# A change to a kernel

A Trainium2 kernel in Tile for eight cores. Each change is traced through the code before it is run; then its result is given, and at the end why.

## The inputs

From the reference program:

~~~python
kernel_name = 'mk_seq_postln_d1_jaxref_r8_e8b795'
~~~

The reference program's inputs, by name, type and shape, before any split over the cores:

~~~text
L0_attn_x: bfloat16 [4, 1024, 128]
L0_attn_Wqa: bfloat16 [128, 64]
L0_attn_Wqb: bfloat16 [64, 128]
L0_attn_Wkva: bfloat16 [128, 32]
L0_attn_Wkvb: bfloat16 [32, 64]
L0_attn_Wout: bfloat16 [128, 128]
L0_attn_bout: bfloat16 [128]
L0_ffn_Wqkv: bfloat16 [6, 128, 3072]
L0_ffn_q_scale: bfloat16 [6, 64]
L0_ffn_k_scale: bfloat16 [6, 64]
L0_ffn_Wo: bfloat16 [6, 1024, 128]
L0_ffn_ln_g: bfloat16 [6, 128]
L0_ffn_ln_b: bfloat16 [6, 128]
L0_ffn_W1: bfloat16 [6, 128, 682]
L0_ffn_b1: bfloat16 [6, 682]
L0_ffn_W2: bfloat16 [6, 341, 128]
L0_ffn_b2: bfloat16 [6, 128]
~~~

## The kernel

This version passes the check below. Parts that the changes do not touch are left out, as marked.

~~~python
import numpy as np
import ml_dtypes
import concourse.bass as bass
from concourse import mybir
bf = mybir.dt.bfloat16
f32 = mybir.dt.float32
AF = mybir.ActivationFunctionType
ALU = mybir.AluOpType
AX = mybir.AxisListType
PSUM = bass.MemoryType.PSUM
NEG = -30000.0
DEPTH = 6
# ... lines 13 to 19 left out
def _bf(a):
    return np.ascontiguousarray(np.asarray(a, np.float32).astype(ml_dtypes.bfloat16))
def _tables():
    t = {}
    t["ident"] = _bf(np.eye(128))
    t["identf"] = np.eye(128).astype(np.float32)
    cen = np.eye(128) - 1.0 / 128
    t["cen"] = _bf(cen)
    t["cenf"] = cen.astype(np.float32)
    t["mean"] = _bf(np.full((128, 128), 1.0 / 128))
    j = np.arange(32)
    inv = 1.0 / 10000.0 ** (2 * j / 64.0)
    base = (2 * j + 0.4 * 64) / (1.4 * 64)
    def rot(theta, sc=1.0):
        m = np.zeros((128, 128))
        for hp in range(2):
            a = 64 * hp + j
            b = a + 32
            m[a, a] = np.cos(theta) * sc
            m[b, a] = -np.sin(theta) * sc
# ... lines 40 to 51 stand in the diff
    own = np.where(jj <= ii, 0.0, NEG)
    prv = np.where(jj >= ii, 0.0, NEG)
# ... lines 54 to 60 stand in the diff
    hs = np.zeros((128, 2))
# ... lines 62 to 71 stand in the diff
    s = np.zeros((80, 1024))
    for r in range(80):
        c[r] = np.cos(fr[:, (r % 8) // 2])
        s[r] = np.sin(fr[:, (r % 8) // 2])
    t["ropec"] = _bf(c)
    t["ropes"] = _bf(s)
    fl = np.zeros((2, 128, 1), np.float32)
# ... lines 79 to 81 left out
def kernel(tc, ins, outs):
    nc = tc.nc
    T = {k: nc.inline_tensor(v, name="tab_" + k) for k, v in _tables().items()}
# ... lines 85 to 90 left out
    with ExitStack() as st:
        cp = st.enter_context(tc.tile_pool(name="const", bufs=1))
        wp = st.enter_context(tc.tile_pool(name="work", bufs=2))
        sp = st.enter_context(tc.tile_pool(name="state", bufs=1))
        lp_ = st.enter_context(tc.tile_pool(name="layer", bufs=2))
        pbig = st.enter_context(tc.tile_pool(name="pbig", bufs=3, space=PSUM))
        psml = st.enter_context(tc.tile_pool(name="psml", bufs=2, space=PSUM))
        def big(shape=(128, 1024), dt=f32):
            return pbig.tile(list(shape), dt, tag="big", name="big")
        def small(shape, dt=f32):
            return psml.tile(list(shape), dt, tag="small", name="small")
        def ctile(name, shape, dt=bf, src=None, eng=None):
            t = cp.tile(list(shape), dt, name=name)
            if src is not None:
                (eng or nc.sync).dma_start(out=t[:], in_=src)
            return t
        xB = wp.tile([128, 8, 128], bf, tag="VY", name="xB", bufs=4)
        nc.sync.dma_start(out=xB[:], in_=X[0].rearrange("(c p) d -> p c d", p=128))
        ident = ctile("ident", (128, 128), src=T["ident"][:, :], eng=nc.scalar)
# ... lines 110 to 115 left out
        ropec = wp.tile([80, 1024], bf, tag="V", name="ropec", bufs=4)
        nc.sync.dma_start(out=ropec[:], in_=T["ropec"][:, :])
        ropes = wp.tile([80, 1024], bf, tag="V", name="ropes", bufs=4)
        nc.scalar.dma_start(out=ropes[:], in_=T["ropes"][:, :])
        causal = ctile("causal", (128, 128), src=T["causal"][:, :])
        Wout = ctile("Wout", (64, 128), src=ins["L0_attn_Wout"][:, :], eng=nc.scalar)
        prow = cp.tile([31, 128], bf, name="prow")
# ... lines 123 to 125 left out
        for i, nm in ((18, "L0_ffn_q_scale"), (24, "L0_ffn_k_scale")):
            nc.scalar.dma_start(out=prow[i : i + 6, 0:64], in_=ins[nm][:, :])
            nc.scalar.dma_start(out=prow[i : i + 6, 64:128], in_=ins[nm][:, :])
        nc.sync.dma_start(out=prow[30:31, :], in_=ins["L0_attn_bout"][:].unsqueeze(0))
        qsb = cp.tile([128, 12, 64], bf, name="qsb")
        nc.scalar.dma_start(out=qsb[:, 0:6, :], in_=ins["L0_ffn_q_scale"][:, :].unsqueeze(0).to_broadcast([128, 6, 64]))
        nc.scalar.dma_start(out=qsb[:, 6:12, :], in_=ins["L0_ffn_k_scale"][:, :].unsqueeze(0).to_broadcast([128, 6, 64]))
        cenf = ctile("cenf", (128, 128), f32, src=T["cenf"][:, :])
        identf = ctile("identf", (128, 128), f32, src=T["identf"][:, :])
# ... lines 135 to 141 stand in the diff
        flag = cp.tile([128, 1], f32, name="flag")
        nc.sync.dma_start(out=flag[:], in_=T["flag"][bass.ds(half, 1)].rearrange("o p f -> (o p) f"))
# ... lines 144 to 152 stand in the diff
            w1 = lp_.tile([128, 6, 128], bf, tag="W1", name="W1")
            w2 = lp_.tile([128, 3, 128], bf, tag="W2", name="W2")
            Wl[l], Wol[l], W1l[l], W2l[l] = w, wo, w1, w2
            W1g[l] = lp_.tile([128, 6, 128], bf, tag="W1g", name="W1g")
# ... lines 157 to 180 left out
        recf = [sp.tile([128, 8, 128], bf, name=f"recf{s}") for s in range(4)]
        allrec = recy + rech + recp + recf
        cc = st.enter_context(
            tc.collective(replica_groups=[list(range(8))], shared_outs=[r[:] for r in allrec], sems=len(allrec))
        )
        semof = {id(r): cc.sems[i] for i, r in enumerate(allrec)}
        def bcast(rec, src):
            if len(rec.shape) == 4:
                cc.remote_dma_broadcast_einops(rec[:], src, remote_sem=semof[id(rec)], repeat="R p a f -> S p R a f")
            else:
                cc.remote_dma_broadcast_einops(rec[:], src, remote_sem=semof[id(rec)], repeat="R p f -> S p R f")
            cc.wait_inc(semof[id(rec)], 16, acquire=[rec[:]])
        ppsum = small((128, 31), bf)
        nc.tensor.transpose(ppsum[:], prow[:], ident[0:31, 0:31])
        pc = cp.tile([128, 31], f32, name="pc")
        nc.vector.tensor_copy(pc[:], ppsum[:])
# ... lines 197 to 203 stand in the diff
        clampsmall(pc[:, 18:30], 12)
        clampsmall(qsb[:].rearrange("p a b -> p (a b)"), 768)
        nw = cp.tile([128, 12], f32, name="nw")
        nc.vector.tensor_tensor(nw[:], pc[:, 18:30], pc[:, 18:30], ALU.mult)
        nc.vector.reciprocal(nw[:], nw[:])
        nsel = cp.tile([128, 12, 2], bf, name="nsel")
        for hp in range(2):
# ... lines 211 to 217 stand in the diff
            W = Wl[l]
            for i, o in ((l, 0), (6 + l, 1024)):
                v = W[:, o : o + 1024].rearrange("p (h d) -> p h d", d=64)
                nc.gpsimd.tensor_tensor(v, v, qsb[:, i, :].unsqueeze(1).to_broadcast([128, 16, 64]), ALU.mult)
            bp = small((128, 6))
            for i in range(6):
                nc.tensor.matmul(bp[:, i : i + 1], W1l[l][:, i, :], pcb[:, 6 + l : 7 + l], start=True, stop=True)
            bs = wp.tile([128, 6], bf, tag="bs", name="bs")
            nc.vector.tensor_copy(bs[:], bp[:])
            bt = small((6, 128), bf)
            nc.tensor.transpose(bt[:], bs[:], ident[:])
            nc.vector.tensor_tensor(biasT[:, l, :], bt[:], b1r[:, l, :], ALU.add)
            nc.gpsimd.tensor_scalar(
                W1g[l][:].rearrange("p a b -> p (a b)"), W1l[l][:].rearrange("p a b -> p (a b)"), pc[:, l : l + 1], None, ALU.mult
            )
        WQ = cp.tile([96, 80], bf, name="WQ")
# ... lines 234 to 245 left out
        xT = cp.tile([128, 8, 128], bf, name="xT")
        xp = big((128, 8, 128), bf)
        for c in range(8):
            nc.tensor.transpose(xp[:, c, :], xB[:, c, :], ident[:])
        nc.vector.tensor_copy(xT[:], xp[:])
        xTf = xT[:].rearrange("p a b -> p (a b)")
        ap_ = big((96, 1024))
        for i in range(2):
            nc.tensor.matmul(ap_[:, 512 * i : 512 * i + 512], WA[:], xTf[:, 512 * i : 512 * i + 512], start=True, stop=True)
        AT = wp.tile([96, 1024], bf, tag="VY", name="AT", bufs=4)
        nc.scalar.activation(AT[:], ap_[:], AF.Copy)
        qkp = big((80, 1024))
        qkr = big((80, 1024))
        for i in range(2):
            nc.tensor.matmul(qkp[:, 512 * i : 512 * i + 512], WQ[:], AT[:, 512 * i : 512 * i + 512], start=True, stop=True)
# ... lines 261 to 277 stand in the diff
        for c in range(8):
            nc.tensor.matmul(vps[:, c, :], AT[64:96, 128 * c : 128 * c + 128], WV[64:96, :], start=True, stop=True)
# ... lines 280 to 286 stand in the diff
                for kc in range(c + 1):
                    S = big((128, 2, 4, 128))
                    diag = kc == c
                    if diag:
                        for g in range(2):
                            nc.tensor.matmul(
                                S[:, g], ident[:], causal[:].unsqueeze(1).to_broadcast([128, 4, 128]),
                                start=True, stop=False, skip_group_check=True,
                            )
# ... lines 296 to 302 stand in the diff
                    PT = wp.tile([128, 8, 128], bf, tag="PT2", name="PT1", bufs=3)
                    nc.scalar.activation(
                        PT[:].rearrange("p a b -> p (a b)"), S[:].rearrange("p g a b -> p (g a b)"), AF.Exp, scale=8.0**-0.5
                    )
                    for h in range(8):
                        nc.tensor.matmul(
                            O[:, h, :], PT[:, h, :], Vx[:, kc, h // 4, :],
                            start=(kc == 0 and h == 0), stop=(kc == c), skip_group_check=True,
                        )
                nc.vector.reciprocal(linv1[:, c, :], O[:, :, 8])
                at = wp.tile([128, 64], bf, tag="at1", name="at1")
                nc.vector.tensor_tensor(
                    at[:].rearrange("p (h d) -> p h d", d=8), O[:, :, 0:8],
                    linv1[:, c, :].unsqueeze(2).to_broadcast([128, 8, 8]), ALU.mult,
                )
                atp = small((64, 128), bf)
                nc.tensor.transpose(atp[:], at[:], ident[:])
                ats = wp.tile([64, 128], bf, tag="ats1", name="ats1")
                nc.vector.tensor_copy(ats[:], atp[:])
                yp = small((128, 128))
# ... lines 323 to 345 stand in the diff
            b = recy[s][:, bass.ds(pair + 1, 1), bass.ds(half, 1), :].rearrange("p a b f -> p (a b f)")
            nc.vector.tensor_tensor(y[:], a, b, ALU.add)
            z = wp.tile([128, 128], f32, tag="z1", name="z1")
            xo = xT[:, bass.ds(half * 4 + s, 1), :].rearrange("p a f -> p (a f)")
# ... lines 350 to 359 stand in the diff
        xms = {}
        I32 = mybir.dt.int32
        def nosync(ins, prev):
            tc.add_manual_dep(
# ... lines 364 to 402 stand in the diff
                for hp in range(2):
                    i1 = i0 + 2 * t + hp
                    nc.tensor.transpose(
                        rp[64 * hp : 64 * hp + 64, t, :], rb[:, i1 : i1 + 1].to_broadcast([n, 64]), ident[0:n, 0:n],
                        tile_position=(0, 64 * hp),
                    )
            return rp
        P = {}
        def g_halo(l):
            W = Wl[l]
            hx = wp.tile([128, 48], bf, tag="hx", name="hx", bufs=1)
            hsrc = rech[l][:, bass.ds(pair, 1), :].rearrange("p a f -> p (a f)")
            nc.vector.tensor_scalar(hx[:], hsrc, flag[:, 0:1], None, ALU.mult)
            nc.gpsimd.tensor_copy(xs_cur[0][64:128, 0:1], hx[64:128, 32:33])
            ps = small((128, 8, 32))
            for t in range(8):
                nc.tensor.matmul(ps[:, t, :], W[:, 1024 + 128 * t : 1152 + 128 * t], hx[:, 0:32], start=True, stop=True)
            k1 = wp.tile([128, 8, 32], bf, tag="hk1", name="hk1", bufs=1)
            nc.scalar.activation(k1[:], ps[:], AF.Copy)
# ... lines 422 to 430 stand in the diff
                    vh[:, 512 * i : 512 * i + 512], hx[:, 0:32], W[:, 2048 + 512 * i : 2560 + 512 * i], start=True, stop=True
# ... lines 432 to 651 stand in the diff
            nc.gpsimd.tensor_tensor(r[:], v2[:], mhalf[:, 0:1], ALU.pow)
            ob = wp.tile([128, 128], bf, tag="ob", name="ob")
            nc.vector.tensor_scalar(ob[:], zc[:], r[:, 0:1], None, ALU.mult)
# ... lines 655 to 663 stand in the diff
        def steps(mk, times):
            box = []
            def run():
                if not box:
                    box.append(mk())
                next(box[0], None)
# ... lines 670 to 684 stand in the diff
~~~

## The check

Each version is built for the chip and then run in the instruction-level simulator with its race detector on. The run must end, and the outputs must be finite and agree with the reference within bounds. A version can fail by a data race, a semaphore race, a deadlock, NaN or inf, wrong values, a read of memory that it has not written, or a refusal by the build. The simulator fills memory that was never written with NaN and refuses most reads of bytes that still belong to an earlier tile. Tile gives a tile its slot at its first write; tiles of one tag take their slots in the order in which the code first writes them, while other ready work may be reordered; a deadlock over slots is found when the kernel is built.

## Change 1, to the kernel above

~~~diff
--- before.py
+++ after.py
@@ -40,12 +40,12 @@
             m[b, b] = np.cos(theta) * sc
             m[a, b] = np.sin(theta) * sc
         return m
-    R = np.zeros((128, 64, 128))
-    for p in range(64):
+    R = np.zeros((128, 32, 128))
+    for p in range(32):
         R[:, p, :] = rot(inv * p)
     t["R"] = _bf(R)
-    t["M"] = _bf(rot(-64.0 * inv, base**4))
-    p = np.arange(64)
+    t["M"] = _bf(rot(-32.0 * inv, base**2))
+    p = np.arange(32)
     b4 = np.tile(base, 4)[:, None]
     t["sqk"] = np.stack([b4 ** (p / 16.0), b4 ** (-p / 16.0)], 1).astype(np.float32)
     jj, ii = np.meshgrid(np.arange(32), np.arange(32), indexing="ij")
@@ -54,7 +54,7 @@
     col = np.concatenate([prv, own, prv, own], 0)
     m = np.concatenate([col, col], 1)
     m0 = m.copy()
-    m0[0:32, 32:64] = NEG
+    m0[0:32, 0:32] = NEG
     t["mask2"] = _bf(np.stack([m0, m]))
     kk, qq = np.meshgrid(np.arange(128), np.arange(128), indexing="ij")
     t["causal"] = _bf(np.where(kk <= qq, 0.0, NEG))
@@ -62,10 +62,10 @@
     hs[:64, 0] = 1
     hs[64:, 1] = 1
     t["hsel"] = hs.astype(np.float32)
-    oh = np.zeros((6, 6, 128))
+    oh = np.zeros((6, 6, 256))
     for i in range(6):
         oh[i, i] = 1
-    t["onehot"] = _bf(oh.reshape(6, 768))
+    t["onehot"] = _bf(oh.reshape(6, 1536))
     invf = 1.0 / 10000.0 ** (np.arange(0, 8, 2) / 8.0)
     fr = np.outer(np.arange(1024), invf)
     c = np.zeros((80, 1024))
@@ -135,7 +135,7 @@
         cen = ctile("cen", (128, 128), src=T["cen"][:, :])
         meanm = ctile("meanm", (128, 128), src=T["mean"][:, :])
         hsel = ctile("hsel", (128, 2), f32, src=T["hsel"][:, :])
-        onehot = ctile("onehot", (6, 768), src=T["onehot"][:, :])
+        onehot = ctile("onehot", (6, 1536), src=T["onehot"][:, :])
         mask = ctile("mask", (128, 64), src=T["mask2"][1])
         mask0 = cp.tile([128, 64], bf, name="mask0")
         nc.sync.dma_start(out=mask0[:], in_=T["mask2"][bass.ds(half, 1)].rearrange("o p f -> (o p) f"))
@@ -144,9 +144,9 @@
         Wl, Wol, W1l, W1g, W2l = {}, {}, {}, {}, {}
         b1r = cp.tile([6, DEPTH, 128], bf, name="b1r")
         nc.gpsimd.memset(b1r[:], 0.0)
-        R = ctile("R", (128, 64, 128))
+        R = ctile("R", (128, 32, 128))
         M = ctile("M", (128, 128))
-        sqk = ctile("sqk", (128, 2, 64), f32)
+        sqk = ctile("sqk", (128, 2, 32), f32)
         def load_layer(l):
             w = lp_.tile([128, 3072], bf, tag="Wqkv", name="Wqkv")
             wo = lp_.tile([128, 8, 128], bf, tag="Wo", name="Wo")
@@ -197,7 +197,7 @@
         pcb = cp.tile([128, 31], bf, name="pcb")
         nc.vector.tensor_copy(pcb[:], ppsum[:])
         def clampsmall(t, n):
-            m = wp.tile([128, 768], f32, tag="qn", name="clm")
+            m = wp.tile([128, 768], f32, tag="sq", name="clm", bufs=1)
             nc.vector.tensor_tensor(m[:, :n], t, t, ALU.mult)
             nc.vector.tensor_scalar(m[:, :n], m[:, :n], 1e-30, 1e-15, ALU.is_lt, ALU.mult)
             nc.vector.tensor_tensor(t, t, m[:, :n], ALU.add)
@@ -211,7 +211,7 @@
             nc.vector.tensor_scalar(nsel[:, :, hp], nw[:], hsel[:, hp : hp + 1], None, ALU.mult)
         mhalf = cp.tile([128, 128], f32, name="mhalf")
         nc.gpsimd.memset(mhalf[:], -0.5)
-        ones = cp.tile([128, 1], bf, name="ones")
+        ones = cp.tile([128, 64], bf, name="ones")
         nc.gpsimd.memset(ones[:], 1.0)
         biasT = cp.tile([6, DEPTH, 128], bf, name="biasT")
         def prep_layer(l):
@@ -261,17 +261,16 @@
             nc.tensor.matmul(qkr[:, 512 * i : 512 * i + 512], WR[:], AT[:, 512 * i : 512 * i + 512], start=True, stop=True)
         t1 = wp.tile([80, 1024], bf, tag="V", name="t1", bufs=4)
         t2 = wp.tile([80, 1024], bf, tag="VY", name="t2", bufs=4)
-        qk = wp.tile([80, 1024], bf, tag="osb", name="qk", bufs=3)
+        qk = wp.tile([80, 1024], bf, tag="aT", name="qk")
         nc.vector.tensor_tensor(t1[:], qkp[:], ropec[:], ALU.mult)
         nc.vector.tensor_tensor(t2[:], qkr[:], ropes[:], ALU.mult)
         nc.vector.tensor_tensor(qk[:], t1[:], t2[:], ALU.add)
-        KZ2 = [wp.tile([64, 2, 1024], bf, tag="qkr", name=f"KZ{i}", bufs=4) for i in range(2)]
-        for i in range(2):
-            nc.gpsimd.memset(KZ2[i][:], 0.0)
+        KZ = wp.tile([64, 4, 1024], bf, tag="QK1", name="KZ")
+        nc.gpsimd.memset(KZ[:], 0.0)
         for g in range(2):
             for a in range(4):
                 r = 32 * g + 8 * a
-                (nc.sync if a % 2 else nc.scalar).dma_start(out=KZ2[a // 2][r : r + 8, a % 2, :], in_=qk[64 + 8 * g : 72 + 8 * g, :])
+                (nc.sync if a % 2 else nc.scalar).dma_start(out=KZ[r : r + 8, a, :], in_=qk[64 + 8 * g : 72 + 8 * g, :])
         Vx = cp.tile([128, 8, 2, 9], bf, name="Vx")
         nc.vector.memset(Vx[:], 1.0)
         vps = small((128, 8, 16))
@@ -280,7 +279,7 @@
         nc.vector.tensor_copy(Vx[:, :, :, 0:8], vps[:].rearrange("p c (g d) -> p c g d", g=2))
         linv1 = sp.tile([128, 8, 8], f32, name="linv1")
         ymsg = [sp.tile([128, 2, 128], bf, name=f"ymsg{s}") for s in range(4)]
-        for s in (3, 0, 1, 2):
+        for s in (2, 3, 0, 1):
             for hf in range(2):
                 c = s + 4 * hf
                 O = small((128, 8, 9))
@@ -296,7 +295,7 @@
                     for a in range(4):
                         for g in range(2):
                             nc.tensor.matmul(
-                                S[:, g, a, :], KZ2[a // 2][32 * g : 32 * g + 32, a % 2, 128 * kc : 128 * kc + 128],
+                                S[:, g, a, :], KZ[32 * g : 32 * g + 32, a, 128 * kc : 128 * kc + 128],
                                 qk[32 * g : 32 * g + 32, 128 * c : 128 * c + 128],
                                 start=not diag, stop=True, skip_group_check=True,
                             )
@@ -323,23 +322,26 @@
                 nc.tensor.matmul(yp[:], Wout[:], ats[:], start=True, stop=True)
                 nc.vector.tensor_copy(ymsg[s][:, hf, :], yp[:])
             bcast(recy[s], ymsg[s][:])
-            if s == 3:
+            if s == 2:
                 prep_layer(0)
-        def layernorm(out_ap, xc):
-            xcs = wp.tile([128, 128], f32, tag="xcs", name="xcs")
-            nc.scalar.activation(xcs[:], xc[:], AF.Copy)
-            sq = wp.tile([128, 128], bf, tag="fsq", name="fsq")
-            nc.scalar.activation(sq[:], xc[:], AF.Square)
-            vp = small((128, 1))
-            nc.tensor.matmul(vp[:], sq[:], meanm[:, 0:1], start=True, stop=True)
-            v = wp.tile([128, 1], f32, tag="rv", name="rv")
-            nc.vector.tensor_scalar(v[:], vp[:], 1e-5, None, ALU.add)
-            r = wp.tile([128, 1], f32, tag="rr", name="rr")
-            nc.gpsimd.tensor_tensor(r[:], v[:], mhalf[:, 0:1], ALU.pow)
-            rB = small((128, 128))
-            nc.tensor.transpose(rB[:], r[:].to_broadcast([128, 128]), identf[:])
-            nc.vector.tensor_tensor(out_ap, xcs[:], rB[:], ALU.mult)
-        x1 = [sp.tile([128, 128], f32, name=f"x1_{s}") for s in range(4)]
+        def layernorm(out_ap, xc, m):
+            n = 128 * m
+            xcs = wp.tile([128, 256], f32, tag="xcs", name="xcs")
+            nc.scalar.activation(xcs[:, :n], xc[:], AF.Copy)
+            sq = wp.tile([128, 256], bf, tag="fsq", name="fsq")
+            nc.scalar.activation(sq[:, :n], xc[:], AF.Square)
+            vp = small((128, m))
+            for i in range(m):
+                nc.tensor.matmul(vp[:, i : i + 1], sq[:, 128 * i : 128 * i + 128], meanm[:, 0:1], start=True, stop=True)
+            v = wp.tile([128, 2], f32, tag="rv", name="rv")
+            nc.vector.tensor_scalar(v[:, :m], vp[:], 1e-5, None, ALU.add)
+            r = wp.tile([128, 2], f32, tag="rr", name="rr")
+            nc.gpsimd.tensor_tensor(r[:, :m], v[:, :m], mhalf[:, 0:m], ALU.pow)
+            rB = small((128, n))
+            for i in range(m):
+                nc.tensor.transpose(rB[:, 128 * i : 128 * i + 128], r[:, i : i + 1].to_broadcast([128, 128]), identf[:])
+            nc.vector.tensor_tensor(out_ap, xcs[:, :n], rB[:], ALU.mult)
+        x1 = [sp.tile([128, 256], f32, name=f"x1_{u}") for u in range(2)]
         def first_ln(s):
             y = wp.tile([128, 128], f32, tag="y1", name="y1")
             a = recy[s][:, bass.ds(pair, 1), bass.ds(half, 1), :].rearrange("p a b f -> p (a b f)")
@@ -350,10 +352,10 @@
             nc.vector.scalar_tensor_tensor(z[:], y[:], pc[:, 30:31], xo, ALU.add, ALU.add)
             zc = small((128, 128))
             nc.tensor.matmul(zc[:], cenf[:], z[:], start=True, stop=True)
-            layernorm(x1[s][:], zc)
+            layernorm(x1[s // 2][:, 128 * (s % 2) : 128 * (s % 2) + 128], zc, 1)
         def make_xs(x, xs):
-            nc.gpsimd.tensor_copy(xs[0:64, 0:128], x[0:64, :])
-            nc.gpsimd.tensor_copy(xs[64:128, 1:129], x[64:128, :])
+            nc.gpsimd.tensor_copy(xs[0:64, 0:256], x[0:64, :])
+            nc.gpsimd.tensor_copy(xs[64:128, 1:257], x[64:128, :])
         xs_cur = {}
         xs2 = {}
         xcur = list(x1)
@@ -364,39 +366,37 @@
                 ins.ins, prev.ins.name,
                 mybir.DependencyInfo(mybir.DependencyClass.NoSync, mybir.DependencyReason.DATA), reason="table order",
             )
-        def layer_input(l, s):
-            xs = wp.tile([128, 129], bf, tag=f"xsa{s}", name=f"xsa{s}", bufs=2)
-            make_xs(xcur[s], xs)
-            xs_cur[s] = xs
-            if s == 3:
-                nc.gpsimd.memset(xs[0:64, 128:129], 0.0)
+        def layer_input(l, u):
+            xs = wp.tile([128, 257], bf, tag=f"xsa{u}", name=f"xsa{u}", bufs=2)
+            make_xs(xcur[u], xs)
+            xs_cur[u] = xs
+            if u == 1:
+                nc.gpsimd.memset(xs[0:64, 256:257], 0.0)
                 m = wp.tile([128, 48], bf, tag="hmsg", name="hmsg", bufs=2)
                 nc.gpsimd.memset(m[:], 0.0)
-                nc.gpsimd.tensor_copy(m[:, 0:33], xs[:, 96:129])
+                nc.gpsimd.tensor_copy(m[:, 0:33], xs[:, 224:257])
                 bcast(rech[l], m[:])
-        linv2 = sp.tile([128, DEPTH * 4, 16], bf, name="linv2")
-        def rsqrt_norm(n2, n, c0):
-            nv = wp.tile([n, 32], f32, tag=f"nv{n}", name="nv")
-            x = nv[:, c0:32]
-            nc.vector.tensor_scalar(x, n2[:, c0:32], 1e-24, None, ALU.max)
-            it = wp.tile([n, 32], I32, tag=f"it{n}", name="it")
-            nc.vector.tensor_scalar(it[:, c0:32], x.bitcast(I32), 1, -1, ALU.logical_shift_right, ALU.bitwise_xor)
-            iy = wp.tile([n, 32], I32, tag=f"iy{n}", name="iy")
-            nc.vector.tensor_scalar(iy[:, c0:32], it[:, c0:32], 1.0, float(0x5F3759E0), ALU.mult, ALU.add)
-            y = iy[:, c0:32].bitcast(f32)
-            h = wp.tile([n, 32], f32, tag=f"nh{n}", name="nh")
-            t = wp.tile([n, 32], f32, tag=f"nt{n}", name="nt")
-            hh, tt = h[:, c0:32], t[:, c0:32]
+        lsum = sp.tile([128, DEPTH * 4], f32, name="lsum")
+        rmax = sp.tile([128, 1024], bf, name="rmax")
+        nc.gpsimd.memset(rmax[:], 0.0)
+        def rsqrt_norm(n2, n, w):
+            def tl(nm, dt):
+                return wp.tile([n, w], dt, tag=f"{nm}{n}", name=nm)
+            x = tl("nv", f32)[:]
+            nc.vector.tensor_scalar(x, n2, 1e-24, None, ALU.max)
+            it = tl("it", I32)[:]
+            nc.vector.tensor_scalar(it, x.bitcast(I32), 1, -1, ALU.logical_shift_right, ALU.bitwise_xor)
+            iy = tl("iy", I32)[:]
+            nc.vector.tensor_scalar(iy, it, 1.0, float(0x5F3759E0), ALU.mult, ALU.add)
+            y = iy.bitcast(f32)
+            hh, tt = tl("nh", f32)[:], tl("nt", f32)[:]
             nc.vector.tensor_tensor(hh, y, y, ALU.mult)
             nc.vector.tensor_tensor(hh, hh, x, ALU.mult)
             nc.vector.tensor_scalar(tt, hh, 0.375, -1.25, ALU.mult, ALU.add)
             nc.vector.tensor_tensor(tt, tt, hh, ALU.mult)
-            rb = wp.tile([n, 32], bf, tag=f"rb{n}", name="rb")
-            nc.vector.scalar_tensor_tensor(rb[:, c0:32], tt, 1.875, y, ALU.add, ALU.mult)
+            rb = tl("rb", bf)
+            nc.vector.scalar_tensor_tensor(rb[:], tt, 1.875, y, ALU.add, ALU.mult)
             return rb
-        def norm_weights(n2, sq, i0, pi):
-            for t in range(8):
-                nc.tensor.matmul(n2[:, i0 + 2 * t : i0 + 2 * t + 2], sq[:, t, :], nsel[:, pi, :], start=True, stop=True)
         def bcast_norm(rb, i0, n):
             rp = small((128, 8, n), bf)
             for t in range(8):
@@ -422,9 +422,10 @@
             sq = wp.tile([128, 8, 32], bf, tag="hsq", name="hsq", bufs=1)
             nc.gpsimd.tensor_tensor(sq[:], k1[:], k1[:], ALU.mult)
             yield
-            n2 = small((32, 32))
-            norm_weights(n2, sq, 16, 6 + l)
-            rb = rsqrt_norm(n2, 32, 16)
+            n2 = small((32, 16))
+            for t in range(8):
+                nc.tensor.matmul(n2[:, 2 * t : 2 * t + 2], sq[:, t, :], nsel[:, 6 + l, :], start=True, stop=True)
+            rb = rsqrt_norm(n2[:], 32, 16)
             vh = big((32, 1024))
             for i in range(2):
                 nc.tensor.matmul(
@@ -432,220 +433,228 @@
                 )
             nc.scalar.activation(P["VY", 0][0:32, :], vh[:], AF.Copy)
             yield
-            rp = bcast_norm(rb, 16, 32)
-            kn = wp.tile([128, 8, 32], bf, tag="hkn", name="hkn", bufs=1)
-            nc.vector.tensor_tensor(kn[:], k1[:], rp[:], ALU.mult)
+            rp = bcast_norm(rb, 0, 32)
+            nc.vector.tensor_tensor(k1[:], k1[:], rp[:], ALU.mult)
             ps = small((128, 32, 8))
             for i in range(32):
-                nc.tensor.matmul(ps[:, i, :], R[:, 32 + i, :], kn[:, :, i], start=True, stop=True, skip_group_check=True)
+                nc.tensor.matmul(ps[:, i, :], R[:, i, :], k1[:, :, i], start=True, stop=True, skip_group_check=True)
             kh = wp.tile([128, 8, 32], bf, tag="kh", name="kh", bufs=1)
             nc.vector.tensor_tensor(
-                kh[:], ps[:].rearrange("p i t -> p t i"), sqk[:, 1, 32:64].unsqueeze(1).to_broadcast([128, 8, 32]), ALU.mult
+                kh[:], ps[:].rearrange("p i t -> p t i"), sqk[:, 1, :].unsqueeze(1).to_broadcast([128, 8, 32]), ALU.mult
             )
             yield
             kp = small((128, 8, 32))
             nc.tensor.matmul(kp[:], M[:], kh[:], start=True, stop=True)
-            kpv = wp.tile([128, 8, 32], bf, tag="kpvh", name="kpvh", bufs=1)
-            nc.scalar.activation(kpv[:], kp[:], AF.Copy)
-            P["kold", 0] = kpv[:]
-        def g_proj(l, s):
+            nc.scalar.activation(P["KK", 0][:].rearrange("p (t b) i -> p t b i", b=8)[:, :, 0, 0:32], kp[:], AF.Copy)
+        def g_proj(l, u):
             W = Wl[l]
-            xs = xs_cur[s]
-            if s > 0:
-                nc.gpsimd.tensor_copy(xs[64:128, 0:1], xs_cur[s - 1][64:128, 128:129])
-            xa = xs[:, 0:128]
-            q1s, sqs = [], []
-            for nm, o in (("q", 0), ("k", 1024)):
+            xs = xs_cur[u]
+            if u:
+                nc.gpsimd.tensor_copy(xs[64:128, 0:1], xs_cur[0][64:128, 256:257])
+            qk1 = wp.tile([128, 2, 8, 256], bf, tag="QK1", name="QK1")
+            sq = wp.tile([128, 2, 8, 256], bf, tag="sq", name="sq", bufs=1)
+            for a in (1, 0):
+                for th in range(2):
+                    ts = slice(4 * th, 4 * th + 4)
+                    ps = big((128, 4, 256))
+                    for t in range(4):
+                        o = 1024 * a + 128 * (4 * th + t)
+                        nc.tensor.matmul(ps[:, t, :], W[:, o : o + 128], xs[:, 0:256], start=True, stop=True)
+                    nc.scalar.activation(qk1[:, a, ts, :], ps[:], AF.Copy)
+                    (nc.gpsimd if a else nc.vector).tensor_tensor(sq[:, a, ts, :], qk1[:, a, ts, :], qk1[:, a, ts, :], ALU.mult)
+            yield
+            for c in range(2):
+                s = 2 * u + c
+                vp = big()
+                for i in range(2):
+                    nc.tensor.matmul(
+                        vp[:, 512 * i : 512 * i + 512], xs[:, 128 * c : 128 * c + 128], W[:, 2048 + 512 * i : 2560 + 512 * i],
+                        start=True, stop=True,
+                    )
+                V = wp.tile([128, 1024], bf, tag="V", name="V", bufs=4)
+                nc.scalar.activation(V[:], vp[:], AF.Copy)
+                VY = wp.tile([128, 1024], bf, tag="VY", name="VY", bufs=4)
+                nc.sync.dma_start(out=VY[32:128, :], in_=V[0:96, :])
+                if s:
+                    nc.sync.dma_start(out=VY[0:32, :], in_=P["V", s - 1][96:128, :])
+                P["V", s], P["VY", s] = V, VY
+            yield
+            n2 = small((128, 2, 2, 16))
+            for a in (0, 1):
+                for c in range(2):
+                    for t in range(8):
+                        nc.tensor.matmul(
+                            n2[:, c, a, 2 * t : 2 * t + 2], sq[:, a, t, 128 * c : 128 * c + 128], nsel[:, 6 * a + l, :],
+                            start=True, stop=True,
+                        )
+            rb = rsqrt_norm(n2[:].rearrange("p c a h -> p (c a h)"), 128, 64)
+            for a in (1, 0):
+                for c in range(2):
+                    rp = bcast_norm(rb, 32 * c + 16 * a, 128)
+                    v = qk1[:, a, :, 128 * c : 128 * c + 128]
+                    nc.vector.tensor_tensor(v, v, rp[:], ALU.mult)
+            yield
+            if u == 0:
+                for w in range(2):
+                    P["KK", w] = wp.tile([128, 64, 64], bf, tag="KK", name="KK")
+            Q = wp.tile([128, 64, 32], bf, tag="Q", name="Q")
+            KK = P["KK", u]
+            P["Q", u] = Q
+            src = qk1[:].rearrange("p a t (b i) -> p (a t b) i", i=32)
+            for g in range(4):
                 ps = big((128, 8, 128))
+                for i in range(8):
+                    nc.tensor.matmul(ps[:, i, :], R[:, 8 * g + i, :], src[:, :, 8 * g + i], start=True, stop=True, skip_group_check=True)
+                for a in (1, 0):
+                    dst = KK[:, :, 32 + 8 * g : 40 + 8 * g] if a else Q[:, :, 8 * g : 8 * g + 8]
+                    nc.vector.tensor_tensor(
+                        dst, ps[:, :, 64 * a : 64 * a + 64].rearrange("p i m -> p m i"),
+                        sqk[:, a, 8 * g : 8 * g + 8].unsqueeze(1).to_broadcast([128, 64, 8]), ALU.mult,
+                    )
+            yield
+            KB = KK[:].rearrange("p (t b) i -> p t b i", b=8)
+            for th in range(2):
+                ps = big((128, 4, 8, 32))
+                for t2 in range(2):
+                    nc.tensor.matmul(
+                        ps[:, 2 * t2 : 2 * t2 + 2], M[:], KK[:, 32 * th + 16 * t2 : 32 * th + 16 * t2 + 16, 32:64], start=True, stop=True
+                    )
+                nc.scalar.activation(KB[:, 4 * th : 4 * th + 4, 1:8, 0:32], ps[:, :, 0:7, :], AF.Copy)
+                if u == 0:
+                    K1 = P["KK", 1][:].rearrange("p (t b) i -> p t b i", b=8)
+                    nc.scalar.activation(K1[:, 4 * th : 4 * th + 4, 0, 0:32], ps[:, :, 7, :], AF.Copy)
+        order = {"gelu": None, "exp": None}
+        def g_attn(l, u):
+            x = xcur[u]
+            Q, KK = P["Q", u], P["KK", u]
+            PTs = []
+            for c in range(2):
+                s = 2 * u + c
+                S = big((128, 2, 8, 2, 32))
+                mk = mask0 if s == 0 else mask
+                for hp in range(2):
+                    nc.tensor.matmul(
+                        S[:, hp].rearrange("p t r i -> p t (r i)"), ident[:], mk[:].unsqueeze(1).to_broadcast([128, 8, 64]),
+                        start=True, stop=False, skip_group_check=True,
+                    )
                 for t in range(8):
-                    nc.tensor.matmul(ps[:, t, :], W[:, o + 128 * t : o + 128 * t + 128], xa, start=True, stop=True)
-                q1 = wp.tile([128, 8, 128], bf, tag=f"{nm}1", name=f"{nm}1", bufs=4)
-                nc.scalar.activation(q1[:], ps[:], AF.Copy)
-                sq = wp.tile([128, 8, 128], bf, tag=f"{nm}sq", name=f"{nm}sq", bufs=3)
-                (nc.vector if nm == "q" else nc.gpsimd).tensor_tensor(sq[:], q1[:], q1[:], ALU.mult)
-                q1s.append(q1), sqs.append(sq)
-            yield
-            vp = big()
-            for i in range(2):
-                nc.tensor.matmul(vp[:, 512 * i : 512 * i + 512], xa, W[:, 2048 + 512 * i : 2560 + 512 * i], start=True, stop=True)
-            V = wp.tile([128, 1024], bf, tag="V", name="V", bufs=4)
-            nc.scalar.activation(V[:], vp[:], AF.Copy)
-            VY = wp.tile([128, 1024], bf, tag="VY", name="VY", bufs=4)
-            nc.sync.dma_start(out=VY[32:128, :], in_=V[0:96, :])
-            P["V", s], P["VY", s] = V, VY
-            n2 = small((128, 32))
-            norm_weights(n2, sqs[0], 0, l)
-            norm_weights(n2, sqs[1], 16, 6 + l)
-            rb = rsqrt_norm(n2, 128, 0)
-            yield
-            qn = wp.tile([128, 2, 8, 128], bf, tag="qn", name="qn")
-            for i in range(2):
-                rp = bcast_norm(rb, 16 * i, 128)
-                nc.vector.tensor_tensor(qn[:, i], q1s[i][:], rp[:], ALU.mult)
-            yield
-            src = qn[:].rearrange("p a t (b i) -> p (a t b) i", i=64)
-            o = wp.tile([128, 2, 8, 128], bf, tag="qkr", name="qkr", bufs=4)
-            dst = o[:].rearrange("p a t (b hh i) -> p a (t b) hh i", b=2, hh=2)
-            for hh in (1, 0):
-                ps = big((128, 32, 32))
-                for i in range(32):
-                    nc.tensor.matmul(
-                        ps[:, i, :], R[:, 32 * hh + i, :], src[:, :, 32 * hh + i], start=True, stop=True, skip_group_check=True
-                    )
-                nc.vector.tensor_tensor(
-                    dst[:, :, :, hh, :], ps[:].rearrange("p i (a tb) -> p a tb i", a=2),
-                    sqk[:, :, 32 * hh : 32 * hh + 32].unsqueeze(2).to_broadcast([128, 2, 16, 32]), ALU.mult,
+                    for b in range(4):
+                        for hp in range(2):
+                            pr = slice(64 * hp, 64 * hp + 64)
+                            rt, r = b // 2, b % 2
+                            m = 8 * t + 4 * c + b
+                            nc.tensor.matmul(
+                                S[64 * rt : 64 * rt + 64, hp, t, r, :], KK[pr, m, :], Q[pr, m, :],
+                                start=False, stop=True, skip_group_check=True, tile_position=(64 * hp, 64 * rt),
+                            )
+                PT = wp.tile([128, 2, 8, 2, 32], bf, tag="PT2", name="PT2", bufs=3)
+                e = nc.scalar.activation(
+                    PT[:].rearrange("p a b c d -> p (a b c d)"), S[:].rearrange("p a b c d -> p (a b c d)"), AF.Exp, scale=8.0,
+                    accum_out=lsum[:, 4 * l + s : 4 * l + s + 1],
                 )
-            P["qk", s] = o
-            yield
-            kpp = small((128, 8, 2, 32))
-            nc.tensor.matmul(
-                kpp[:], M[:], o[:, 1].rearrange("p t (b two i) -> p t b two i", two=2, i=32)[:, :, :, 1, :], start=True, stop=True
-            )
-            kp = wp.tile([128, 8, 2, 32], bf, tag="kp", name="kp", bufs=4)
-            nc.scalar.activation(kp[:], kpp[:], AF.Copy)
-            P["kp", s] = kp
-            if s < 3:
-                P["kold", s + 1] = kp[:, :, 1, :]
-                nc.sync.dma_start(out=P["VY", s + 1][0:32, :], in_=V[96:128, :])
-        order = {"gelu": None, "exp": None}
-        def g_attn(l, s):
-            x = xcur[s]
-            V, VY, qkr, kp, kpold = P["V", s], P["VY", s], P["qk", s], P["kp", s], P["kold", s]
-            q, k = qkr[:, 0], qkr[:, 1]
-            S = big((128, 2, 8, 2, 32))
-            mk = mask0 if s == 0 else mask
-            for hp in range(2):
-                nc.tensor.matmul(
-                    S[:, hp].rearrange("p t r i -> p t (r i)"), ident[:], mk[:].unsqueeze(1).to_broadcast([128, 8, 64]),
-                    start=True, stop=False, skip_group_check=True,
-                )
-            for t in range(8):
-                for hp in range(2):
-                    pr = slice(64 * hp, 64 * hp + 64)
-                    def kb(b):
-                        return k[pr, t, 32 * b : 32 * b + 32]
-                    lx = [kb(0), kb(1), kb(2), kb(3)]
-                    qx = [1, 1, 3, 3]
-                    ly = [kpold[pr, t, :], kb(0), kp[pr, t, 0, :], kb(2)]
-                    qy = [0, 0, 2, 2]
-                    for r, (ls, qs) in enumerate(((lx, qx), (ly, qy))):
-                        for b in range(4):
-                            nc.tensor.matmul(
-                                S[32 * b : 32 * b + 32, hp, t, r, :], ls[b], q[pr, t, 32 * qs[b] : 32 * qs[b] + 32],
-                                start=False, stop=True, skip_group_check=True, tile_position=(64 * hp, 32 * b),
-                            )
-            PT = wp.tile([128, 2, 8, 2, 32], bf, tag="PT2", name="PT2", bufs=3)
-            e = nc.scalar.activation(
-                PT[:].rearrange("p a b c d -> p (a b c d)"), S[:].rearrange("p a b c d -> p (a b c d)"), AF.Exp, scale=8.0
-            )
-            if s == 0 and order["gelu"] is not None:
-                nosync(e, order["gelu"])
-            order["exp"] = e
-            yield
-            O = big((128, 2, 8, 2, 32))
-            lpA = small((128, 16))
-            lpB = small((128, 16))
-            for t in range(8):
-                for hp in range(2):
-                    for qb in range(4):
-                        rt = qb // 2
+                if s == 0 and order["gelu"] is not None:
+                    nosync(e, order["gelu"])
+                order["exp"] = e
+                PTs.append(PT)
+            yield
+            aT = wp.tile([128, 8, 256], bf, tag="aT", name="aT")
+            for c in range(2):
+                s = 2 * u + c
+                PT, V, VY = PTs[c], P["V", s], P["VY", s]
+                lB = big((128, 2, 8, 2, 32))
+                for rt in range(2):
+                    for hp in range(2):
                         rows = slice(64 * rt, 64 * rt + 64)
-                        reg = 0 if qb % 2 else 1
-                        vt = V if qb % 2 else VY
-                        h = 2 * t + hp
                         nc.tensor.matmul(
-                            O[64 * hp : 64 * hp + 64, rt, t, qb % 2, :], vt[rows, 64 * h : 64 * h + 64], PT[rows, hp, t, reg, :],
-                            start=True, stop=True, skip_group_check=True, tile_position=(64 * rt, 64 * hp),
+                            lB[64 * hp : 64 * hp + 64, rt], ones[rows, :], PT[rows, hp], start=True, stop=True,
+                            skip_group_check=True, tile_position=(64 * rt, 64 * hp),
                         )
-            for t in range(8):
-                for hp in range(2):
-                    for qb in range(4):
-                        rt = qb // 2
-                        rows = slice(64 * rt, 64 * rt + 64)
-                        reg = 0 if qb % 2 else 1
-                        h = 2 * t + hp
-                        lp = lpB if rt else lpA
-                        nc.tensor.matmul(
-                            lp[32 * qb : 32 * qb + 32, h : h + 1], PT[rows, hp, t, reg, :], ones[rows, :],
-                            start=True, stop=True, skip_group_check=True, tile_position=(64 * rt, 32 * qb),
-                        )
-            li = linv2[:, 4 * l + s, :]
-            with nc.allow_low_precision(reason="softmax denominators feed a bf16 product"):
-                nc.vector.reciprocal(li[0:64, :], lpA[0:64, :])
-                nc.vector.reciprocal(li[64:128, :], lpB[64:128, :])
-            osb = wp.tile([128, 8, 2, 64], bf, tag="osb", name="osb", bufs=3)
-            nc.scalar.activation(
-                osb[:].rearrange("p t r i -> p r t i"), O[:].rearrange("p r t b i -> p r t (b i)"), AF.Copy
-            )
-            yield
-            lb = small((128, 8, 128), bf)
-            for t in range(8):
-                for hp in range(2):
-                    nc.tensor.transpose(
-                        lb[64 * hp : 64 * hp + 64, t, :], li[:, 2 * t + hp : 2 * t + hp + 1].to_broadcast([128, 64]), ident[:],
-                        tile_position=(0, 64 * hp),
-                    )
-            aT = wp.tile([128, 8, 128], bf, tag="aT", name="aT")
-            nc.vector.tensor_tensor(aT[:], osb[:].rearrange("p t r i -> p t (r i)"), lb[:], ALU.mult)
-            yp = small((128, 128))
+                li = wp.tile([128, 1024], bf, tag="li", name="li")
+                with nc.allow_low_precision(reason="softmax denominators feed a bf16 product"):
+                    nc.vector.reciprocal(li[:], lB[:].rearrange("p a b c d -> p (a b c d)"))
+                O = big((128, 2, 8, 2, 32))
+                for t in range(8):
+                    for r in range(2):
+                        for hp in range(2):
+                            for rt in range(2):
+                                rows = slice(64 * rt, 64 * rt + 64)
+                                vt = V if r else VY
+                                h = 2 * t + hp
+                                nc.tensor.matmul(
+                                    O[64 * hp : 64 * hp + 64, rt, t, r, :], vt[rows, 64 * h : 64 * h + 64], PT[rows, hp, t, r, :],
+                                    start=True, stop=True, skip_group_check=True, tile_position=(64 * rt, 64 * hp),
+                                )
+                osb = wp.tile([128, 1024], bf, tag="osb", name="osb")
+                nc.scalar.activation(osb[:], O[:].rearrange("p a b c d -> p (a b c d)"), AF.Copy)
+                dst = aT[:, :, 128 * c : 128 * c + 128].rearrange("p t (rt f) -> p rt t f", rt=2)
+                def v4(z):
+                    return z[:].rearrange("p (rt t f) -> p rt t f", rt=2, t=8)
+                nc.vector.tensor_tensor(dst, v4(osb), v4(li), ALU.mult)
+                nc.gpsimd.tensor_tensor(rmax[:], rmax[:], li[:], ALU.max)
+            yield
+            yp = small((128, 256))
             for t in range(8):
                 nc.tensor.matmul(yp[:], Wol[l][:, t, :], aT[:, t, :], start=(t == 0), stop=(t == 7))
-            xm = wp.tile([128, 128], f32, tag=f"xm{s}", name="xm")
+            xm = wp.tile([128, 256], f32, tag=f"xm{u}", name="xm")
             nc.vector.tensor_tensor(xm[:], yp[:], x[:], ALU.add)
-            xms[s] = xm
-            xs = wp.tile([128, 129], bf, tag=f"xsf{s}", name=f"xsf{s}", bufs=2)
-            xs2[s] = xs
+            xms[u] = xm
+            xs = wp.tile([128, 257], bf, tag=f"xsf{u}", name=f"xsf{u}", bufs=2)
+            xs2[u] = xs
             make_xs(xm, xs)
-            if s == 3:
+            if u == 1:
                 m = wp.tile([128, 16], bf, tag="pmsg", name="pmsg")
                 nc.gpsimd.memset(m[:], 0.0)
-                nc.gpsimd.tensor_copy(m[64:128, 0:1], xs[64:128, 128:129])
+                nc.gpsimd.tensor_copy(m[64:128, 0:1], xs[64:128, 256:257])
                 bcast(recp[l], m[:])
-        def g_ffn(l, s):
-            xm, xs = xms[s], xs2[s]
-            if s == 0 and l >= 0:
+        def g_ffn(l, u):
+            xm, xs = xms[u], xs2[u]
+            if u == 0:
                 hsrc = recp[l][64:128, bass.ds(pair, 1), 0:1].rearrange("p a f -> p (a f)")
                 nc.vector.tensor_scalar(xs[64:128, 0:1], hsrc, flag[64:128, 0:1], None, ALU.mult)
             else:
-                nc.gpsimd.tensor_copy(xs[64:128, 0:1], xs2[s - 1][64:128, 128:129])
-            xc = small((128, 128))
-            nc.tensor.matmul(xc[:], cen[:], xs[:, 0:128], start=True, stop=True)
-            xn = wp.tile([128, 128], bf, tag="xn", name="xn", bufs=3)
-            layernorm(xn[:], xc)
-            yield
-            hg = big((128, 8, 128))
-            nc.tensor.matmul(hg[:, 0:4, :], biasT[:, l, :], onehot[:, 0:512], start=True, stop=False, skip_group_check=True)
-            nc.tensor.matmul(hg[:, 4:6, :], biasT[:, l, :], onehot[:, 512:768], start=True, stop=False, skip_group_check=True)
-            for i in range(6):
-                nc.tensor.matmul(hg[:, i, :], W1g[l][:, i, :], xn[:], start=False, stop=True, skip_group_check=True)
-            gl = wp.tile([128, 3, 128], bf, tag="gl", name="gl")
-            g = nc.scalar.activation(gl[:], hg[:, 3:6, :], AF.Gelu)
-            if s == 1:
+                nc.gpsimd.tensor_copy(xs[64:128, 0:1], xs2[0][64:128, 256:257])
+            xc = small((128, 256))
+            nc.tensor.matmul(xc[:], cen[:], xs[:, 0:256], start=True, stop=True)
+            xn = wp.tile([128, 256], bf, tag="xn", name="xn")
+            layernorm(xn[:], xc, 2)
+            yield
+            hgs = []
+            for g in (1, 0):
+                hg = big((128, 4, 256))
+                o = 768 * g
+                nc.tensor.matmul(hg[:, 0:2, :], biasT[:, l, :], onehot[:, o : o + 512], start=True, stop=False, skip_group_check=True)
+                nc.tensor.matmul(hg[:, 2, :], biasT[:, l, :], onehot[:, o + 512 : o + 768], start=True, stop=False, skip_group_check=True)
+                for i in range(3):
+                    nc.tensor.matmul(hg[:, i, :], W1g[l][:, 3 * g + i, :], xn[:], start=False, stop=True, skip_group_check=True)
+                hgs.append(hg)
+            gl = wp.tile([128, 3, 256], bf, tag="gl", name="gl")
+            g = nc.scalar.activation(gl[:], hgs[0][:, 0:3, :], AF.Gelu)
+            if u == 1:
                 nosync(g, order["exp"])
             order["gelu"] = g
-            hT = wp.tile([128, 3, 128], bf, tag="hT", name="hT")
-            nc.vector.tensor_tensor(hT[:], hg[:, 0:3, :], gl[:], ALU.mult)
-            yield
-            fp = small((128, 128))
+            hT = wp.tile([128, 3, 256], bf, tag="hT", name="hT")
+            nc.vector.tensor_tensor(hT[:], hgs[1][:, 0:3, :], gl[:], ALU.mult)
+            yield
+            fp = small((128, 256))
             for i in range(3):
                 nc.tensor.matmul(fp[:], W2l[l][:, i, :], hT[:, i, :], start=(i == 0), stop=(i == 2))
-            xo = wp.tile([128, 128], f32, tag=f"xo{s}", name="xo")
+            xo = wp.tile([128, 256], f32, tag=f"xo{u}", name="xo")
             nc.vector.scalar_tensor_tensor(xo[:], fp[:], pc[:, 12 + l : 13 + l], xm[:], ALU.add, ALU.add)
-            xcur[s] = xo
+            xcur[u] = xo
             if l + 1 < DEPTH:
-                layer_input(l + 1, s)
+                layer_input(l + 1, u)
             else:
                 yield
-                final(s, xo)
-        def final(s, x):
+                for c in range(2):
+                    final(2 * u + c, xo[:, 128 * c : 128 * c + 128], x1[u][:, 128 * c : 128 * c + 128])
+        def final(s, x, x0):
             z = wp.tile([128, 128], f32, tag="z1", name="z1")
-            nc.vector.tensor_tensor(z[:], x[:], x1[s][:], ALU.add)
+            nc.vector.tensor_tensor(z[:], x, x0, ALU.add)
             zc = small((128, 128))
             nc.tensor.matmul(zc[:], z[:], cenf[:], start=True, stop=True)
             v = wp.tile([128, 1], f32, tag="fv", name="fv")
-            sq = wp.tile([128, 128], bf, tag="fsq", name="fsq")
-            nc.scalar.activation(sq[:], zc[:], AF.Square, accum_out=v[:])
+            sq = wp.tile([128, 256], bf, tag="fsq", name="fsq")
+            nc.scalar.activation(sq[:, 0:128], zc[:], AF.Square, accum_out=v[:])
             v2 = wp.tile([128, 1], f32, tag="fv2", name="fv2")
             nc.vector.tensor_scalar(v2[:], v[:], 1.0 / 128, 1e-5, ALU.mult, ALU.add)
             r = wp.tile([128, 1], f32, tag="fr", name="fr")
@@ -655,9 +664,10 @@
             bcast(recf[s], ob[:])
             o4 = out.rearrange("b (hf c p) d -> c p (b hf) d", hf=2, p=128)
             nc.sync.dma_start(out=o4[s], in_=recf[s][:])
-        for s in (3, 0, 1, 2):
+        for s in (2, 3, 0, 1):
             first_ln(s)
-            layer_input(0, s)
+            if s % 2:
+                layer_input(0, s // 2)
         plan = []
         def put(t, f):
             plan.append((t, len(plan), f))
@@ -670,15 +680,15 @@
             for t in times:
                 put(t, run)
         for l in range(DEPTH):
-            b = 14 * l
+            b = 13 * l
             if 0 < l < DEPTH - 1:
                 put(b + 3.6, lambda l=l: load_layer(l + 1))
             if l + 1 < DEPTH:
-                put(b + 9.6, lambda l=l: prep_layer(l + 1))
+                put(b + 8.2, lambda l=l: prep_layer(l + 1))
             steps(lambda l=l: g_halo(l), [b - 0.4, b + 1.3, b + 2.3, b + 3.3])
-            for s in range(4):
-                steps(lambda l=l, s=s: g_proj(l, s), [b + 0.5 * s + i for i in range(5)])
-                steps(lambda l=l, s=s: g_attn(l, s), [b + 0.5 * s + 5.2 + i for i in range(3)])
-                steps(lambda l=l, s=s: g_ffn(l, s), [b + 8.75 + 0.5 * ((s - 1) % 4) + i for i in range(4)])
+            for u in range(2):
+                steps(lambda l=l, u=u: g_proj(l, u), [b + 0.5 * u + i for i in range(5)])
+                steps(lambda l=l, u=u: g_attn(l, u), [b + 0.5 * u + 5 + i for i in range(3)])
+                steps(lambda l=l, u=u: g_ffn(l, u), [b + 9 - 0.5 * u + i for i in range(4)])
         for _, _, f in sorted(plan, key=lambda z: (z[0], z[1])):
             f()
~~~

### Trace

1. The hunks, in order.
- Tables: `R` has 32 positions, `M` is `rot(-32.0 * inv, base**2)`, `sqk` has 32 positions, `m0` masks columns 0:32, and `onehot` has 1536 columns.
- Tiles: `onehot`, `R` and `sqk` are resized. `clm` moves to tag "sq" (bufs=1), and `ones` becomes 64 wide.
- First attention: `qk` moves to tag "aT", the two `KZ2` tiles become one `KZ` under "QK1", and the order is (2, 3, 0, 1).
- `layernorm` takes `m`; `x1`, `xm` and `xo` are 256 wide and `xs` 257; `lsum` and `rmax` are new.
- `rsqrt_norm` takes a width, and the halo uses `R[:, i]` and writes into `KK`.
- `g_proj`, `g_attn` and `g_ffn` work on pairs `u`, with tags QK1, sq, KK, Q and li.
- `final`, the first loop and the plan follow (13 per layer).

2. Tables. Is moving the key back 32 consistent? Queries carry `base**(p/16)` and keys `base**(-p/16)`. A previous-block key at p-32 carries an extra `base**(32/16)`, which is `base**2`, and the rotation is -32. Scores depend only on differences of position, so blocks of 32 agree with the former blocks of 64. The mask: `r = b % 2`, and block 0 of chunk 0 is rt=0, r=0. Its previous keys are rows 0:32, columns 0:32, exactly `m0[0:32, 0:32] = NEG`.

3. `onehot`: row i is one over 256i to 256i+255. For g=1, o=768 is block 3, matching `W1g[l][:, 3 * g + i, :]`. `hgs[0]` is g=1 and goes to Gelu, as `hg[:, 3:6, :]` did. `hg[:, 0:2]` fills bank 0 and `hg[:, 2]` half of bank 1. Each bank's `start=True` comes before its `start=False` matmuls.

4. `KZ`: 4*1024*2 = 8192 bytes, equal to `QK1` (2*8*256*2). The memset covers all 64 rows before the DMAs fill 8-row strips, and the score reads rows 32g to 32g+31. Rows 32g of `KZ` write bank g of `S`, so two row tiles never share a bank.

5. `layernorm` with m=2: `vp` is (128, 2), one column per 128 tokens. `rB` is 256 fp32, 1 KiB of a bank, with column block i from `r[:, i]`. For m=1 the output is `x1[s // 2]` at 128*(s % 2). Input 1 is made after s=3 and input 0 after s=1, so both halves are written before each `make_xs`.

6. `xs`: columns 0:256 of the lower half and 1:257 of the upper half come from `make_xs`. Who writes `xs[64:128, 0]`? For u=0 it is the halo at b-0.4, before the projection at b; for u=1 it is the copy from column 256. In the FFN, u=1 runs first (8.5) and needs `xs2[0]`, made at b+7. u=0 takes it from `recp`, sent at 7.5. `xs[0:64, 256:257]` has its memset before `hmsg` reads 224:257. No column is read unwritten.

7. `rsqrt_norm`: `n2` is (c, a, h), so its column is 32c+16a+2t+hp. `bcast_norm(rb, 32 * c + 16 * a, 128)` reads exactly that. The halo has 16 columns and offset 0. Each instruction's PSUM input is single: `n2` in the first op, `rp` in the multiply.

8. "sq" with bufs=1 is the sharpest slot question. u=0 writes it at b, u=1 at b+0.5, yet u=0's readers, the `n2` matmuls, are emitted at b+2. Can they be blocked by u=1's write? They need u=0's squares, which came earlier, and one of two small slots. The halo's `n2` can hold only one. On the PE ahead of them stand u=1's projections, the V products and `vh`. Their PSUM is emptied by ScalarE copies, none of which reads `sq`. So even with every engine in code order, u=1's squares wait for `n2`, and `n2` does not wait for them. No cycle.

9. "PT2", bufs=3: s=0 to 2 take the slots, and s=3's Exp waits for PT0's readers at b+6. Those need `lB` and `O` in big. With S3 holding one of three slots, `lB` and `O` take the other two once earlier Exps have emptied them. PT0 is free when `O`'s matmuls finish, before any ScalarE evacuation of `O`. So s=3's Exp proceeds even at the head of ScalarE's queue. The cycle suspected here does not form.

10. `KK`, 64 blocks of 64, index 8t+b. Both tiles are named at b+3 by u=0. Own halves 32:64: `KK[:, :, 32 + 8 * g : 40 + 8 * g]`, g=0..3, gives 32 to 63. Previous halves for b=1..7: `KB[:, ..., 1:8, 0:32]` from blocks 0..6. Block 0 of KK[0] comes from the halo at b+3.3, and block 0 of KK[1] from `ps[:, :, 7, :]` at b+4. The score matmuls read at b+5 and b+5.5, and the `M` matmuls read only columns 32:64, written a segment earlier, so every byte is written first.

11. Scores: c=0, t=0, b=0 gives m=0 into `S[0:64, hp, 0, 0, :]`; c=1, t=7, b=3 gives m=63 into rt=1, r=1. Row tile hp always writes bank hp (8*2*32 = 512 fp32). The Trainium skill's PSUM page says different row tiles may not access one bank at once; here they are in separate banks. The mask matmul's `start=True` sets the bits of all 512 columns, so the scores add.

12. `lB` and `O`: row tile rt writes bank rt, column tile hp. The rows of `ones`, `V` and `PT` all start at 64rt. r=0 uses `VY`, whose rows 0:64 are the previous block and block 0; r=1 uses `V` rows 0:64, blocks 0 and 1. `VY[0:32]` comes from `vh` for s=0 (b+1.3, after the tile's creation at b+1), otherwise from `P["V", s - 1]`. `li` and `osb` share (rt, t, f), and `aT` is written as t, 64rt+f, token order. All agree.

13. New accumulators: `lsum` takes `accum_out` without a memset. Does that read stale bytes? `final` uses `accum_out=v[:]` on a fresh tile and passes its arithmetic, so the output is plainly written rather than added to old contents, and nothing printed reads `lsum`. `rmax` has its memset and GpSimd takes only SBUF operands: `rmax` and `li`.

14. Space, per partition. Growth: QK1 16, sq 8, KK 16, Q 8, li 4, aT 4, rmax 2, onehot 1.5, and about 6 KiB of wider small tiles, near 65.5. Removed: R 8, q1/k1 16, qsq/ksq 12, qn 8, qkr 16, kp 4, osb 2, about 2 of others, near 68. The footprint does not grow. PSUM remains three two-bank and two one-bank slots.

15. Plan: the generators have five, three and four segments, matching their times; the last FFN segment exists only where `final` runs. Gelu u=1 follows s=3's Exp, and the next s=0 Exp follows u=0's Gelu at b+10, with no loop. `prep_layer` at 8.2 precedes layer b+13. The load of `R` lies in lines left out; its form is not decided here.

16. Weighing: no printed line gives a fault. The riskiest new access is u=1's write to the single "sq" slot, closed by `n2` depending only on u=0's squares and small slots. The riskiest read, block 0 of `KK`, is closed by the halo's copy and `K1[...]`. The forecast is a pass, with the hidden `R` load and slot scheduling as remaining doubt.

Verdict before the run: it passes the check (chance of passing: 80 in 100).

### Result

The version was refused by the build.

~~~text
AssertionError: tensor_tensor on nc.gpsimd: max with in0 dt.bfloat16, in1 dt.bfloat16 and out dt.bfloat16 has no Pool-engine datapath: with a floating-point out the Pool engine runs only pow, or add, subtract and mult on floating-point inputs (neuron-cc: NCC_IBIR766 "the Pool engine only supports pow/add/subtract/mult for float TensorTensor", or NCC_IXCG966 / NCC_IXCG083 when in0 is a 32- or 64-bit integer); use nc.vector.tensor_tensor
~~~

## Trying a fix

The message refuses a `tensor_tensor` on `nc.gpsimd` whose operation is max and whose in0, in1 and out are all bfloat16: with a floating-point output the Pool engine runs only pow, add, subtract and mult. The line is the new `nc.gpsimd.tensor_tensor(rmax[:], rmax[:], li[:], ALU.max)` in `g_attn`, where `rmax` and `li` are both `bf` tiles of 1024 columns. Step 13 of the trace looked only at the memory space of these operands, not at the operation. The other printed GpSimd `tensor_tensor` lines use mult or pow, both allowed. The repair tried here keeps the running maximum of the reciprocals and computes it on an engine that has max for `tensor_tensor`. The Vector engine is the one the message names, it takes both SBUF operands, and they start in the same partition, so only the engine name changes.

~~~diff
--- before.py
+++ after.py
@@ -591,5 +591,5 @@
                     return z[:].rearrange("p (rt t f) -> p rt t f", rt=2, t=8)
                 nc.vector.tensor_tensor(dst, v4(osb), v4(li), ALU.mult)
-                nc.gpsimd.tensor_tensor(rmax[:], rmax[:], li[:], ALU.max)
+                nc.vector.tensor_tensor(rmax[:], rmax[:], li[:], ALU.max)
             yield
             yp = small((128, 256))
~~~

The maximum moves to an engine that has it, with the same tiles, types and shape, so the refusal should go. No space or slot count changes. The `rmax` chain starts from its memset and nothing printed reads it. `li` now has only Vector readers, which removes a wait on GpSimd. The remaining doubt is a second fault that the build stopped before reaching, such as a slot deadlock over the single `sq` buffer or the space total. Chance of passing: 77 in 100.

The patched version passed the check.

The run confirms that the build takes the maximum on the Vector engine and that the outputs agree; the patched version was not run on a chip. The patch cures the fault and keeps the running maximum. No printed line carries `rmax` to an output, so the agreement of the outputs does not test its values. "nothing printed reads it" is false to the letter: the update reads `rmax[:]` itself. No other printed line needs mending.

## Why change 1 failed

The deciding rule is the builder's, and it concerns the engine and the operation, not the shape, slot or schedule. The Trainium skill's GPSIMD page also sends elementwise add, mul and max to VectorE, but for speed. Before the change no printed line asked GpSimd for a maximum: `rmax` did not exist, and the softmax denominators went through `nc.vector.reciprocal` alone.

The trace in hindsight. Step 13 fell short. Its closing words, "GpSimd takes only SBUF operands", are true, but they test the memory and leave the operation untested.

The printed code gave reason to ask. `ALU.max` appears elsewhere in the printed lines only on `nc.vector`, as a `tensor_scalar` in `rsqrt_norm`. The new line was thus the only Pool maximum in sight. That contrast raises the question; the rule itself comes from the message.

Step 16 then named the "sq" slot as the riskiest new access and did not mention this line. Its statement that no printed line gives a fault was false. The recounted sums of step 14 hold: about 65.5 KiB added against about 68 KiB removed. The patched version keeps the layout and the "sq" slot that steps 8 and 14 examined, and it passed.

To carry over. When a change adds an elementwise `tensor_tensor` on `nc.gpsimd`, check the ALU operation together with the dtypes: by the builder's message, a floating-point output allows only pow, or add, subtract and mult on floating-point inputs.
